# A change to a kernel

A Trainium2 kernel in raw Bass. Each change is traced through the code before it is run; then its result is given, and at the end why.

## The inputs

From the reference program:

~~~python
kernel_name = 'mk_adaln_d2_jaxref_r8_193ed4'
~~~

The reference program's inputs, by name, type and shape:

~~~text
L0_attn_x: float32 [4, 1024, 128]
L0_attn_Wk: float32 [128, 128]
L0_attn_bk: float32 [128]
L0_attn_Wv: float32 [128, 512]
L0_attn_bv: float32 [512]
L0_attn_Wf: float32 [512, 128]
L0_attn_bf: float32 [128]
L0_ffn_router_w: float32 [8, 128]
L0_ffn_router_bias: float32 [8]
L0_ffn_sw1: float32 [128, 256]
L0_ffn_sw3: float32 [128, 256]
L0_ffn_sw2: float32 [256, 128]
L0_ffn_ew1: float32 [8, 128, 128]
L0_ffn_ew2: float32 [8, 128, 128]
L0_c: float32 [4, 128]
L0_wmod: float32 [128, 768]
L1_attn_qkv_w: float32 [384, 128]
L1_attn_proj_w: float32 [128, 128]
L1_attn_proj_b: float32 [128]
L1_attn_curvature: float32 [1, 4, 1, 1]
L1_ffn_router_w: float32 [16, 128]
L1_ffn_bias: float32 [16]
L1_ffn_gate_w: float32 [16, 128, 128]
L1_ffn_up_w: float32 [16, 128, 128]
L1_ffn_down_w: float32 [16, 128, 128]
L1_ffn_sh_gate_w: float32 [128, 256]
L1_ffn_sh_up_w: float32 [128, 256]
L1_ffn_sh_down_w: float32 [256, 128]
L1_c: float32 [4, 128]
L1_wmod: float32 [128, 768]
~~~

## The kernel

This version passes the check below. Parts that the changes do not touch are left out, as marked.

~~~python
from contextlib import ExitStack
import numpy as np
import concourse.bass as bass
from concourse import mybir
P = 128
B, N, D = 4, 1024, 128
NT = N // P
CH = 512
NC = N // CH
HEADS, HD = 16, 8
# ... lines 11 to 16 stand in the diff
K_MAX, K_HYP = PAIRS + 3, PAIRS + 3 + 9
LN_EPS = 1e-5
MASK = -1e38
ARG_GAP = float(np.float32(1.0 + 1e-07) - np.float32(1.0))
# ... lines 21 to 24 left out
HEAD_ORDER = [12, 13, 14, 15, 4, 5, 10, 11, 0, 1, 2, 3, 6, 7, 8, 9]
F32, BF16 = mybir.dt.float32, mybir.dt.bfloat16
ALU, ACT, AX = mybir.AluOpType, mybir.ActivationFunctionType, mybir.AxisListType
STEPS = []
for _c in range(NC):
    for _kb in range(4 * (_c + 1)):
        _q0 = max(_c * CH, _kb * P)
        STEPS.append((_c, _kb, _q0, (_c + 1) * CH - _q0, _kb >= 4 * _c))
NS = len(STEPS)
PIECES = []
for _qb in range(NT):
    for _half in range(_qb // 4 + 1):
        _w = min(CH, (_qb + 1) * P - _half * CH)
        PIECES.append((_qb, _half * CH, _w, 2 * _qb + _half))
# ... lines 39 to 42 left out
def diagonals(g):
    return g // NS * sum(x[4] for x in STEPS) + sum(x[4] for x in STEPS[:g % NS])
def hyp_diagonals(k):
    return sum(STEPS[i // 2][4] for i in range(k))
# ... lines 47 to 52 left out
def piece_groups(l, u, chunks):
    groups = []
    for p, (qb, _, wd, _) in enumerate(PIECES):
        if qb // 4 in chunks:
            heads = max_heads(l, u)
            n = min(CH // wd, len(heads))
            groups += [(u, j, n, p) for j in heads[::n]]
# ... lines 60 to 62 left out
HYP_HALVES = 2 * NS
HYP_POS = [1 + k for k in range(HYP_HALVES)]
NOBODY = -1
def hyp_at(p):
    return HYP_POS.index(p) if p in HYP_POS else NOBODY
# ... lines 68 to 70 left out
STD_UNITS = (UNITS, UNITS - 1)
POSITIONS = (UNITS * NS, max(3 * NS, HYP_POS[-1] + 5) + 1)
# ... lines 73 to 83 left out
JOBS = [score_jobs(l) for l in range(2)]
# ... lines 85 to 89 left out
OUTS = [output_order(l) for l in range(2)]
def side_plan(l, more):
    plan = {p: [] for p in range(-1, POSITIONS[l] + 1)}
    def pieces(u, first, last, chunks=BOTH):
# ... lines 94 to 104 left out
    if l == 0:
# ... lines 106 to 110 left out
        for u in range(1, UNITS):
            first = NS * (u - 1)
# ... lines 113 to 143 left out
SIDE = {(l, more): side_plan(l, more) for l in range(2) for more in (False, True)}
# ... lines 145 to 169 left out
        self.first = [2 * NC + experts * c for c in range(NC)]
        self.last = [2 * NC + experts * (c + 1) - 1 for c in range(NC)]
# ... lines 172 to 175 left out
def adaln_kernel(nc, ins, out):
    with ExitStack() as ctx:
        def sb(name, shape, dt=F32):
            return ctx.enter_context(nc.sbuf_tensor(name, shape, dt))
        def sem(name):
            s = ctx.enter_context(nc.semaphore(name))
            loop_sems.append(s)
            return s
        loop_sems = []
        ps = ctx.enter_context(nc.psum_tensor("ps", [P, 8, CH], F32))
# ... lines 186 to 227 left out
        ones32 = sb("ones32", [P, 32])
# ... lines 229 to 243 left out
        pr = sb("pr", [P, 3, 4, CH])
        wb = sb("wb", [P, 2, 4, CH])
        osb = sb("osb", [P, 2, CH])
        rsb = sb("rsb", [P, 2, CH])
        on = sb("on", [P, UNITS, N])
# ... lines 249 to 255 left out
        wmod = [pr[:].rearrange("p a b c -> p (a b c)")[:, 6 * D * l:6 * D * (l + 1)] for l in range(2)]
# ... lines 257 to 259 left out
        gb = wb[:, 1]
        parts = wb[:].rearrange("p a b c -> p (a b c)").bitcast(BF16)[:, 0:6 * N].rearrange(
# ... lines 262 to 265 left out
        F = [wb[:, 1, 2:4].rearrange("p a n -> p (a n)"), on[:, 2, :]]
        squares = [rsb[:], pr[:, 0, 0:2]]
        cmpa = pr[:, 0].rearrange("p a b -> p (a b)")
# ... lines 269 to 272 left out
        def hyp_x(k):
            c, _, q0, wd, _ = STEPS[k // 2]
            return wb[:, 0, 2 * (k % 2):2 * (k % 2) + 2, q0 - c * CH:q0 - c * CH + wd]
        def hyp_z(b, k):
            c, _, q0, wd, _ = STEPS[k // 2]
# ... lines 278 to 283 stand in the diff
        tp = on[:, 3, CH + 256:CH + 256 + 96].bitcast(BF16).rearrange("p (t s i h) -> p t s i h", t=NT, s=2, i=3)
        tp9 = on[:, 1, 0:288].bitcast(BF16).rearrange("p (t s r) -> p t s r", t=NT, s=2)
        trow = [on[0:36, 3, 0:CH].bitcast(BF16), on[0:36, 2, 0:CH].bitcast(BF16)]
        nbc = on
# ... lines 288 to 290 left out
        gates_dram = nc.dram_tensor("gates_scratch", [2, NC, 16, CH], F32, kind="Internal").ap()
        qparts = nc.dram_tensor("qparts_scratch", [2, HD, 3, HEADS, N], BF16, kind="Internal").ap()
        kparts = nc.dram_tensor("kparts_scratch", [2, 3, HD, HEADS, N], BF16, kind="Internal").ap()
        s_first = ctx.enter_context(nc.semaphore("s_first"))
        s_late = ctx.enter_context(nc.semaphore("s_late"))
# ... lines 296 to 305 left out
        class Attn:
            def __init__(self, l):
                n = f"a{l}_"
# ... lines 309 to 314 left out
                self.ops = [sem(n + f"ops{u}") for u in range(UNITS)]
                self.maxrow = [sem(n + f"maxrow{u}") for u in range(UNITS)]
                self.side = sem(n + "side")
                self.side_out = sem(n + "side_out")
                self.nmp = sem(n + "nmp")
                self.scores = sem(n + "scores")
# ... lines 321 to 326 stand in the diff
                    self.on, self.gelu = sem(n + "on"), sem(n + "gelu")
                self.final = sem(n + "final")
                self.x = sem(n + "x")
        at = [Attn(0), Attn(1)]
        v_ones, tables = sem("v_ones"), sem("tables")
        gb_in = [sem(f"gb_in{r}") for r in range(4)]
        sq_ready, ss_ready, ss_cl = sem("sq_ready"), sem("ss_ready"), sem("ss_cl")
        norm_ready, factors, scaled = sem("norm_ready"), sem("factors"), sem("scaled")
        t_norms, t_col, t_sum, t_inv, t_chain, t_parts, t_ps, t_row, t_krow = (sem("t_" + n) for n in (
# ... lines 336 to 339 left out
        h_prod, h_arg, h_sq, h_root, h_sum, h_log, h_lin, h_score, h_sub, h_exp, h_cut, h_pv = (
            sem("h_" + n) for n in ("prod", "arg", "sq", "root", "sum", "log", "lin", "score", "sub", "exp", "cut",
                                    "pv"))
        y_turn, y_T = sem("y_turn"), sem("y_T")
        class FfnSems:
            def __init__(self, l):
                n = f"f{l}_"
# ... lines 347 to 356 left out
        x_for = [None, at[0].x, fs[0].x, None]
        def chunk(t, c):
            return t[:, c * CH:(c + 1) * CH]
        def tensor_program(pe, b):
            def turn_tiles(src, bank, done, first=None):
                for t in range(NT):
                    if first:
                        first(t)
# ... lines 365 to 367 left out
            def idle(bank, times):
                for _ in range(times):
# ... lines 370 to 380 left out
            def attention(l):
                a = at[l]
                more = b > 0 if l == 0 else b + 1 < B
# ... lines 384 to 392 left out
                if l:
# ... lines 394 to 401 left out
                    def head_sums(i, c):
                        pe.wait_ge(sq_ready, 2 * i + c + 1)
                        if i:
                            pe.wait_ge(a.proj_used, 3 + c)
                        pe.matmul(ps[:, (6 if i else 0) + c, :], w["heads8"][:], squares[i][:, c, :], start=True,
                                  stop=True).then_inc(ss_ready, 1)
# ... lines 408 to 442 left out
                def side_job(kind, g, what):
# ... lines 444 to 450 left out
                    if kind == "piece":
                        u, j0, heads, p = what
                        qb, k0, wd, _ = PIECES[p]
# ... lines 454 to 499 left out
                def take_banks():
# ... lines 501 to 509 left out
                    if n >= 2:
                        hyperbolic, i, pair = JOBS[l][n - 2]
                        if hyperbolic:
                            pe.wait_ge(h_arg, i + 1)
                        else:
                            pe.wait_ge(a.exps, 2 * i + pair + 1)
                    return 2 * (n % 2)
                def scores(g, extra):
                    u, s = divmod(g, NS)
                    c, kb, q0, wd, diag = STEPS[s]
                    k = K_MAX if has_max(l, u) else PAIRS
                    o0 = q0 - c * CH
# ... lines 522 to 526 left out
                    for pair in range(2):
                        bank = take_banks()
                        for j in range(2):
                            o = ps[:, bank + j, o0:o0 + wd]
                            mm = pe.matmul(o, kop[0:k, slot(l, u), 2 * pair + j, kb * P:(kb + 1) * P],
                                           qop[0:k, slot(l, u), 2 * pair + j, q0:q0 + wd], start=True, stop=True)
                            if j == 0 and extra and (pair or l == 0):
# ... lines 534 to 537 left out
                def hyp_scores(k):
                    c, kb, q0, wd, diag = STEPS[k // 2]
                    o0 = q0 - c * CH
# ... lines 541 to 543 left out
                    for j in range(2):
                        mm = pe.matmul(ps[:, bank + j, o0:o0 + wd],
                                       kop[0:K_HYP, slot(l, HYP_UNIT), 2 * (k % 2) + j, kb * P:(kb + 1) * P],
                                       qop[0:K_HYP, slot(l, HYP_UNIT), 2 * (k % 2) + j, q0:q0 + wd],
                                       start=True, stop=True)
                    mm.then_inc(h_prod, 1)
                def out_before(u, c):
                    same = [i for i, (_, v, d) in enumerate(OUTS[l]) if is_hyp(l, v) == is_hyp(l, u)
                            and (v, d) < (u, c)]
                    return max(same, default=-1) + 1
                def values(g, extra):
                    u, s = divmod(g, NS)
                    c, kb, q0, wd, diag = STEPS[s]
                    o0 = q0 - c * CH
                    last = kb == 4 * c + 3
                    if diag:
                        pe.wait_ge(a.cut, diagonals(g + 1))
                    else:
                        pe.wait_ge(a.exps, 2 * (g + 1))
                    if kb == 0:
                        if g == 0:
# ... lines 565 to 585 stand in the diff
                    if diag:
                        pe.wait_ge(h_cut, hyp_diagonals(k + 1))
                    else:
                        pe.wait_ge(h_exp, k + 1)
                    if kb == 0 and c and k % 2 == 0:
                        pe.wait_ge(a.o_out, out_before(HYP_UNIT, c))
                    z = hyp_z(b, k)
                    for i in range(2):
                        j = 2 * (k % 2) + i
                        h = 4 * HYP_UNIT + j
                        mm = pe.matmul(ps[32 * j:32 * j + 32, 5, o0:o0 + wd], vt[:, kb, 32 * h:32 * h + 32],
                                       z[:, i], start=kb == 0, stop=kb == 4 * c + 3, tile_position=(0, 32 * j))
                    mm.then_inc(h_pv, 1)
                def jobs_at(p):
                    return [x for x in SIDE[l, more][p] if x[1] is not None]
# ... lines 601 to 609 left out
                steps = STD_UNITS[l] * NS
                scores(0, [])
                for p in range(POSITIONS[l] + 1):
                    extra = jobs_at(p)
                    if p + 1 < steps:
# ... lines 615 to 620 stand in the diff
                        side_job(*x)
                    if l and hyp_at(p) != NOBODY:
                        hyp_scores(hyp_at(p))
                if l:
                    turns = [count("turn", (i, u, c)) for i, (_, u, c) in enumerate(OUTS[l])]
# ... lines 626 to 630 left out
                            mm.then_inc(y_turn, 1)
                    for c in range(NC):
                        pe.wait_ge(y_T, c + 1)
# ... lines 634 to 639 stand in the diff
                        pe.wait_ge(s_late, late)
                    for c in range(NC):
                        for u in range(UNITS):
                            pe.wait_ge(a.gelu, UNITS * c + u + 1)
                            mm = pe.matmul(ps[:, c, :], w["wf"][:, u, :], on[:, u, c * CH:(c + 1) * CH],
                                           start=u == 0, stop=u == UNITS - 1)
                        mm.then_inc(a.final, 1)
            def ffn(l, b, guest):
# ... lines 648 to 659 left out
                def up(i):
# ... lines 661 to 668 left out
                    elif i >= 2 and f.gated:
# ... lines 670 to 676 left out
                def down(i):
# ... lines 678 to 683 left out
                    pe.matmul(ps[:, c, :], wt, fh[:, i % 3, :], start=i < NC,
                              stop=i == f.last[c]).then_inc(g.down, 1)
# ... lines 686 to 701 left out
            first = Guest(attention(0))
# ... lines 703 to 710 left out
        def scalar_program(act, b):
# ... lines 712 to 726 left out
            def values_out():
                a = at[0]
# ... lines 729 to 732 left out
            def prepare():
                a = at[1]
                def square(i, c):
                    act.wait_ge(norm_ready, 2 * i + c + 1)
                    nc.scalar.activation(squares[i][:, c, :], chunk((on[:, 0, :], kT[:])[i], c),
                                         ACT.Square).then_inc(sq_ready, 1)
                def factor(i, c):
                    n = 2 * i + c
                    r = chunk(F[i], c)
                    act.wait_ge(ss_ready, n + 1)
# ... lines 743 to 755 left out
                nc.scalar.copy(tA, ps[:, 2, 0:64]).then_inc(t_col, 1)
# ... lines 757 to 772 left out
            def attention(l):
                a = at[l]
                more = l == 1 and b + 1 < B
                if l == 0:
                    exp_tables()
                def std0(c):
                    y = sd[:, 0, 4 * c:4 * c + 4]
                    act.wait_ge(ln_var[0], c + 1)
                    link(nc.scalar.activation(y, mv[:, 4 * c:4 * c + 4, 1], ACT.Ln, bias=consts[:, 0:1]))
# ... lines 782 to 788 stand in the diff
                    act.wait_ge(a.s_out, i + 1)
                    nc.scalar.activation(rsb[:, i % 2, :], rsb[:, i % 2, :], ACT.Exp, scale=-1.0).then_inc(a.rs, 1)
                def hyp_max_root(c):
                    z = nr[:, 0, :].rearrange("p (j q) -> p j q", q=NT)[:, :, 4 * c:4 * c + 4]
# ... lines 793 to 822 left out
                def std_exp(g):
                    u, s = divmod(g, NS)
                    c, kb, q0, wd, _ = STEPS[s]
                    o0 = q0 - c * CH
# ... lines 827 to 835 stand in the diff
                    hyp_max_root(0)
                    hyp_max(0)
                for p in range(POSITIONS[l]):
                    if p < steps:
                        std_exp(p)
                    if l:
                        if hyp_at(p - 4) != NOBODY:
                            hyp_exp(hyp_at(p - 4))
                        if hyp_at(p - 3) != NOBODY:
                            hyp_score(hyp_at(p - 3))
                        if hyp_at(p - 2) != NOBODY:
                            hyp_log(hyp_at(p - 2))
                        if hyp_at(p - 1) != NOBODY:
                            hyp_root(hyp_at(p - 1))
                        if ("maxima", None, (HYP_UNIT, (1,))) in SIDE[l, more][p]:
                            hyp_max_root(1)
                        if ("maxima1", None, (HYP_UNIT, (1,))) in SIDE[l, more][p]:
                            hyp_max(1)
                        for c in range(NC):
                            if ("stats0", None, (c,)) in SIDE[l, more][p]:
# ... lines 856 to 864 stand in the diff
                    for c in range(NC):
                        for u in range(UNITS):
                            act.wait_ge(a.on, NC * u + c + 1)
# ... lines 868 to 873 left out
            def ffn(l, guest):
# ... lines 875 to 879 left out
                for i, (kind, e, c) in enumerate(f.work):
# ... lines 881 to 887 left out
                    elif i >= 3:
# ... lines 889 to 895 left out
            first = Guest(values_out()) if b < B else nobody
            if b:
                layer_norm(3, b - 1)
                ffn(1, first)
            first.until(LAST)
# ... lines 901 to 908 left out
        def vector_program(dve, b):
# ... lines 910 to 914 left out
            def rstd(n, c):
# ... lines 916 to 918 left out
                link(nc.vector.scalar_tensor_tensor(out=z, in0=v, scalar=LN_EPS, in1=z, op0=ALU.add,
# ... lines 920 to 943 left out
            def operand_parts(l, first, p, src, r):
                done = at[l].parts
                nc.vector.tensor_copy(p[:, 0, :], src).then_inc(done, 1)
                dve.wait_ge(done, first + 1)
                link(nc.vector.tensor_tensor(r, src, p[:, 0, :], ALU.subtract))
                nc.vector.tensor_copy(p[:, 1, :], r).then_inc(done, 1)
                dve.wait_ge(done, first + 2)
                nc.vector.tensor_tensor(p[:, 2, :], r, p[:, 1, :], ALU.subtract).then_inc(done, 1)
                dve.wait_ge(done, first + 3)
            def prepare():
                a = at[1]
                q0 = on[:, 0, :]
                dsts = (q0, kT[:])
                dve.wait_ge(tables, 32)
                for i in range(2):
                    for c in range(NC):
# ... lines 960 to 964 left out
                        nc.vector.tensor_tensor(chunk(dsts[i], c), chunk(dsts[i], c), chunk(tmp, c),
                                                ALU.add).then_inc(norm_ready, 1)
# ... lines 967 to 976 left out
            def attention(l):
                a = at[l]
                more = b > 0 if l == 0 else b + 1 < B
# ... lines 980 to 1012 left out
                def hyp_maxima_sum(c):
                    z = of_hyp(nr[:, 0, :], c)
                    dve.wait_ge(hyp_s, 2 * c + 1)
                    nc.vector.tensor_tensor(z, z, of_hyp(nr[:, 1, :], c), ALU.add).then_inc(hyp_mx, 1)
# ... lines 1017 to 1022 left out
                def side_job(kind, g, what):
# ... lines 1024 to 1052 left out
                    if kind == "piece":
                        u, j0, heads, p = what
                        qb, k0, wd, col = PIECES[p]
                        ins_ = nc.vector.tensor_reduce(
                            mx[:, nth(l, u) % 2, j0:j0 + heads, qb, col % 2],
                            ps[:, bank, 0:heads * wd].rearrange("p (j n) -> p j n", j=heads), AX.X, ALU.max,
                            negate=True)
                    elif kind == "max":
# ... lines 1061 to 1070 left out
                    elif kind == "out":
# ... lines 1072 to 1075 left out
                    elif kind == "xT":
                        ins_ = nc.vector.tensor_copy(chunk(xT(b + 1), what[0]), ps[:, bank, :])
                    elif kind == "hT":
                        ins_ = nc.vector.tensor_scalar(chunk(hT(b + 1), what[0]), ps[:, bank, :],
                                                       mod[:, 0, 1, b + 1:b + 2], mod[:, 0, 0, b + 1:b + 2],
                                                       ALU.mult, ALU.add)
                    elif kind == "kp":
                        ins_ = nc.vector.tensor_scalar(chunk(kin, what[0]), ps[:, bank, :], cols[:, C_BK:C_BK + 1],
                                                       None, ALU.add)
                    else:
# ... lines 1086 to 1090 left out
                        y = kT[:].rearrange("p (t u j e) -> p t u j e", t=NT, u=UNITS, j=4)
# ... lines 1092 to 1095 left out
                def outputs_out(i):
                    _, u, c = OUTS[l][i]
                    if is_hyp(l, u):
                        dve.wait_ge(h_pv, 2 * (4 + 8 * c))
                    else:
                        dve.wait_ge(a.pv, NS * u + 4 + 8 * c)
                    if i >= 2:
                        if l:
                            dve.wait_ge(a.side, count("turn", (i - 2,) + OUTS[l][i - 2][1:]))
# ... lines 1105 to 1110 stand in the diff
                    bank = 2 * (JOBS[l].index((True, k, k % 2)) % 2)
                    if k >= 2:
                        dve.wait_ge(h_sum, k - 1)
                    dve.wait_ge(h_prod, k + 1)
                    nc.vector.tensor_scalar(hyp_x(k), ps[:, bank:bank + 2, o0:o0 + wd], -1.0, ARG_GAP, ALU.mult,
# ... lines 1116 to 1119 left out
                    nc.vector.scalar_tensor_tensor(out=hyp_z(b, k), in0=hyp_x(k), scalar=2.0, in1=hyp_x(k), op0=ALU.add,
                                                   op1=ALU.mult).then_inc(h_sq, 1)
                def hyp_shift(k):
                    c, kb, q0, wd, _ = STEPS[k // 2]
# ... lines 1124 to 1126 left out
                    nc.vector.tensor_tensor(z, z, nbc[:, j0:j0 + 2, q0:q0 + wd], ALU.add).then_inc(h_sub, 1)
                if l == 0:
# ... lines 1129 to 1132 left out
                    for kind, n, what in SIDE[l, more][-1]:
# ... lines 1134 to 1136 left out
                else:
                    for x in SIDE[l, more][-1]:
                        side_job(*x)
                for p in range(POSITIONS[l] + 1):
                    for i in range(len(OUTS[l])):
                        if OUTS[l][i][0] == p:
                            outputs_out(i)
# ... lines 1144 to 1154 stand in the diff
                for c in range(NC):
                    dve.wait_ge(a.final, c + 1)
                    y, res = ps[:, (2 if l else 0) + c, :], chunk(xT(b), c)
                    if l == 0:
                        if b:
                            dve.wait_ge(x_done, 32)
                        link(nc.vector.scalar_tensor_tensor(out=chunk(tmp, c), in0=y, scalar=cols[:, C_BF:C_BF + 1],
                                                            in1=chunk(hT(b), c), op0=ALU.add, op1=ALU.add))
                        nc.vector.scalar_tensor_tensor(out=res, in0=chunk(tmp, c), scalar=mod[:, l, j, b:b + 1],
                                                       in1=res, op0=ALU.mult, op1=ALU.add).then_inc(a.x, 1)
                    else:
                        link(nc.vector.tensor_scalar(chunk(tmp, c), y, cols[:, C_PB:C_PB + 1], None, ALU.add))
                        nc.vector.scalar_tensor_tensor(out=res, in0=chunk(tmp, c), scalar=mod[:, l, j, b:b + 1],
                                                       in1=res, op0=ALU.mult, op1=ALU.add).then_inc(a.x, 1)
            def top(dst, src, t_, T, E, k):
# ... lines 1170 to 1174 left out
                nc.vector.tensor_reduce(dst, a4, AX.X, ALU.add)
                link(nc.vector.tensor_reduce(t_, a4.rearrange("p t e f -> p t f e"), AX.X, ALU.add))
                link(nc.vector.tensor_tensor(dst, dst, t_, ALU.subtract))
                link(nc.vector.tensor_tensor(dst, dst, w["after"][:, 16 - E:16].unsqueeze(1).broadcast_to([P, T, E]),
                                             ALU.add))
                link(nc.vector.tensor_scalar(dst, dst, k - 0.5, None, ALU.is_lt))
            def route(l, c, stage):
                f, g = FFN[l], fs[l]
                E, T = f.experts, 4
                tiles = slice(T * c, T * c + T)
# ... lines 1185 to 1191 left out
                if stage == 0:
                    dve.wait_ge(g.score, 1)
                    link(nc.vector.tensor_scalar(s, s, 1.0, None, ALU.add))
                    link(nc.vector.reciprocal(s, s))
                    link(nc.vector.tensor_tensor(sb_, s, w[f"rbias{l}"][:].unsqueeze(1).broadcast_to([P, T, E]),
                                                 ALU.add))
                    if l:
# ... lines 1199 to 1205 left out
                        link(nc.vector.tensor_tensor(lg[:, 3, tiles, 0:4], z[:, :, :, 0], z[:, :, :, 1], ALU.add))
                elif stage == 1:
# ... lines 1208 to 1227 left out
                else:
# ... lines 1229 to 1232 left out
                    if l:
                        link(nc.vector.tensor_tensor(t0, t0, wide(rc), ALU.mult))
                        last = nc.vector.tensor_scalar(t0, t0, 2.5, None, ALU.mult)
                    else:
# ... lines 1237 to 1241 left out
                        last = nc.vector.tensor_tensor(t0, t0, m, ALU.add)
                    last.then_inc(g.parts, 1)
            def ffn(l, b, guest):
                f, g = FFN[l], fs[l]
                def update(c):
                    dve.wait_ge(g.down, f.last[c] + 1)
                    nc.vector.scalar_tensor_tensor(out=chunk(xT(b), c), in0=ps[:, c, :], scalar=mod[:, l, 5, b:b + 1],
                                                   in1=chunk(xT(b), c), op0=ALU.mult, op1=ALU.add).then_inc(g.x, 1)
# ... lines 1250 to 1252 left out
                for i, (kind, e, c) in enumerate(f.work):
# ... lines 1254 to 1270 left out
                    if i - f.first[0] < 4:
                        route(l, 1, i - f.first[0])
                    if i == f.last[0] + 2:
# ... lines 1274 to 1278 left out
            first = Guest(attention(0)) if b < B else nobody
            if b:
                layer_norm(3)
                first.until(-2)
                ffn(1, b - 1, first)
            first.until(LAST + 1)
# ... lines 1285 to 1297 left out
        def pool_program(pool, b):
            chain = [0]
            def products(l):
                f, g = FFN[l], fs[l]
                for i, (kind, e, c) in enumerate(f.work):
# ... lines 1303 to 1308 left out
                    elif f.gated:
# ... lines 1310 to 1312 left out
                        pool.wait_ge(g.down, i - 2)
                        nc.gpsimd.tensor_tensor(fh[:, i % 3, :], ft[i % 3], gb[:, n % 4, :],
                                                ALU.mult).then_inc(g.hid, 1)
# ... lines 1316 to 1325 stand in the diff
                    pool.wait_ge(h_exp, k + 1)
                    nc.gpsimd.affine_select(past, past, [[0, 2], [1, P]], ALU.is_ge, 0.0, base=0,
                                            channel_multiplier=-1).then_inc(h_cut, 1)
            def scale_out(u, c):
                i = NC * u + c
                pool.wait_ge(at[0].o_out, i + 1)
                pool.wait_ge(at[0].rs, i + 1)
                nc.gpsimd.tensor_tensor(on[:, u, c * CH:(c + 1) * CH], osb[:, i % 2, :], rsb[:, i % 2, :],
                                        ALU.mult).then_inc(at[0].on, 1)
            def rstd(n):
                for c in range(NC):
                    pool.wait_ge(ln_var[n], c + 1)
                    v = sd[:, 0, 4 * c:4 * c + 4]
                    nc.gpsimd.tensor_scalar(v, mv[:, 4 * c:4 * c + 4, 1], LN_EPS, None, ALU.add).then_inc(ln_eps, 1)
# ... lines 1340 to 1343 left out
            def geometry():
# ... lines 1345 to 1349 left out
                pool.wait_ge(t_col, 1)
                nc.gpsimd.tensor_tensor(tA.rearrange("p (n h) -> p n h", h=4), tA.rearrange("p (n h) -> p n h", h=4),
                                        hyp[:, 0:4].unsqueeze(1).broadcast_to([P, 16, 4]), ALU.add).then_inc(t_sum, 1)
# ... lines 1353 to 1358 left out
                link(nc.gpsimd.tensor_tensor(tT, tT, tU, ALU.add))
# ... lines 1360 to 1375 left out
                rstd(3)
                products(1)
            if b == B:
# ... lines 1379 to 1387 stand in the diff
            nc.gpsimd.memset(vt[:], 1.0).then_inc(v_ones, 1)
            rstd(1)
            products(0)
            rstd(2)
            geometry()
            for p in range(POSITIONS[1]):
                if p < STD_UNITS[1] * NS:
                    cut(1, p)
                if hyp_at(p - 4) != NOBODY:
                    hyp_cut(hyp_at(p - 4))
                k = hyp_at(p - 2)
                if k != NOBODY:
                    pool.wait_ge(h_log, k + 1)
                    for i in range(2):
                        j = 2 * (k % 2) + i
                        z = hyp_z(b, k)[:, i]
                        nc.gpsimd.tensor_scalar(z, z, hyp[:, 4 + j:5 + j], HYP_EPS, ALU.mult, ALU.add).then_inc(h_lin, 1)
                k = hyp_at(p - 1)
                if k != NOBODY:
                    pool.wait_ge(h_root, k + 1)
                    nc.gpsimd.tensor_tensor(hyp_z(b, k), hyp_z(b, k), hyp_x(k), ALU.add).then_inc(h_sum, 1)
        def sync_program(sp, b):
            def load_rows(l, u, side, i):
                heads = slice(4 * u, 4 * u + 4)
                if side:
                    src = kparts[l, :, :, heads, :].rearrange("i d h n -> (i d) (h n)").unsqueeze(1)
                    sp.dma_start(kop[0:PAIRS, slot(l, u), :, :].rearrange("p h n -> p (h n)"),
                                 src.broadcast_to([3 * HD, 3, 4 * N])).then_inc(at[l].ops[u], 16)
                else:
                    src = qparts[l, :, :, heads, :].rearrange("d i h n -> (d i) (h n)")
                    sp.dma_start(qop[24 * i:24 * i + 24, slot(l, u), :, :].rearrange("p h n -> p (h n)"),
                                 src).then_inc(at[l].ops[u], 16)
# ... lines 1420 to 1423 left out
            def store_heads(l, side, i, heads):
                dst = kparts[l, i] if side else qparts[l, :, i]
                return sp.dma_start(dst[:, heads].rearrange("d h n -> h d n"),
                                    parts[HD * heads.start:HD * heads.stop, side, i])
            def store_hyp(side):
                for i in range(3):
                    sp.wait_ge(at[1].parts, 3 * side + i + 1)
                    store_heads(1, side, i, slice(12, 16)).then_inc(hyp_stored[side], 16)
            def load_geometry():
                for op, rows, ready in ((qop, trow[0], t_row), (kop, trow[1], t_krow)):
                    sp.wait_ge(ready, 1)
                    sp.dma_start(op[TROW:TROW + 9, slot(1, HYP_UNIT), :, :], rows).then_inc(at[1].ops[HYP_UNIT], 16)
            def store_parts(l, side, first, p):
                for i in range(3):
                    sp.wait_ge(at[l].parts, first + i + 1)
                    dst = kparts[l, i] if side else qparts[l, :, i]
                    sp.dma_start(dst.rearrange("d h n -> h d n"), p[:, i]).then_inc(at[l].stored[side], 16)
            def gate_rows(l, guest):
                f, g = FFN[l], fs[l]
                guest.until(-2)
                for c in range(NC):
# ... lines 1445 to 1447 left out
                    for e in range(f.experts):
# ... lines 1449 to 1451 left out
                        sp.dma_start(gb[:, n % 4, :], gates_dram[l, c, e:e + 1, :].broadcast_to([P, CH])).then_inc(
                            gb_in[n % 4], 16)
                        guest.until(n)
            def operands0():
# ... lines 1456 to 1459 left out
                sp.wait_ge(at[0].stored[1], 48)
                load_rows(0, 0, 1, 0)
                yield 5
                sp.wait_ge(at[0].stored[0], 48)
# ... lines 1464 to 1470 left out
            def send_maxima(l, more, u, chunks):
                sp.wait_ge(at[l].side_out, side_count(l, more, "max", (u, chunks)))
                for i in range(3):
                    r = MAXROW + i
                    sp.dma_start(qop[r:r + 1, slot(l, u), :, :].rearrange("p j (q n) -> p (j q) n", n=P),
                                 mrow[32 * i:32 * i + 32, :]).then_inc(at[l].maxrow[u], 16)
            def store_out():
                for c in range(NC):
                    sp.wait_ge(at[0].side_out, side_count(0, True, "out", (c,)))
                    sp.dma_start(out[b - 1, c * CH:(c + 1) * CH, :].rearrange("(t p) d -> p t d", p=P),
                                 xn[:, 4 * c:4 * c + 4, :]).then_inc(x_done, 16)
            def spread_hyp_maxima(c):
                sp.wait_ge(at[1].side_out, side_count(1, b + 1 < B, "max", (HYP_UNIT, (c,))))
# ... lines 1484 to 1486 left out
                sp.dma_start(nbc[:, :, c * CH:(c + 1) * CH], rows.broadcast_to([P, 4, CH])).then_inc(hm_in[c], 16)
            nobody = Guest(iter(()))
            if b == B:
                gate_rows(1, nobody)
                for c in range(NC):
                    sp.wait_ge(x_out, c + 1)
                    sp.dma_start(out[b - 1, c * CH:(c + 1) * CH, :].rearrange("(t p) d -> p t d", p=P),
# ... lines 1494 to 1496 left out
            first = Guest(operands0())
            if b:
                gate_rows(1, first)
            first.until(LAST)
# ... lines 1501 to 1507 left out
            sp.wait_ge(at[0].pv, NS)
# ... lines 1509 to 1511 left out
            sp.wait_ge(at[0].x, NC)
            sp.dma_start(cos, ins["cos"]).then_inc(tables, 16)
            sp.dma_start(qop[MAXROW:MAXROW + 3, slot(1, HYP_UNIT), :, :], ins["onerow"]).then_inc(
                at[1].ops[HYP_UNIT], 16)
            sp.dma_start(sin, ins["sin"]).then_inc(tables, 16)
# ... lines 1517 to 1525 left out
            for side in range(2):
                for i in range(3):
                    store_heads(1, side, i, slice(0, 12)).then_inc(at[1].stored[side], 16)
            for u in (0, 1):
                for side in range(2):
                    if u == 0:
                        sp.wait_ge(at[1].stored[side], 48)
# ... lines 1533 to 1537 left out
            sp.wait_ge(at[1].pv, NS)
            load_unit(1, 2)
            send_maxima(1, b + 1 < B, 2, BOTH)
            if b:
                sp.wait_ge(x_done, 32)
        first_sem, last_sem = loop_sems[0].num, loop_sems[-1].num
# ... lines 1544 to 1554 stand in the diff
                sp.dma_start(xin[:], ins["x"][0].rearrange("(t p) d -> p t d", p=P)).then_inc(x_in, 16)
                sp.dma_start(curvb[:], ins["curv"].rearrange("(a e) -> a e", a=1).broadcast_to([P, 4])).then_inc(
                    s_first, 16)
                for dst, src in first_loads:
                    sp.dma_start(dst, src).then_inc(s_first, 16)
                for l, name in ((0, "L0_wmod"), (1, "L1_wmod")):
                    sp.dma_start(wmod[l], ins[name]).then_inc(s_mod, 16)
            @block.gpsimd
            def _(pool):
# ... lines 1564 to 1568 left out
                nc.gpsimd.memset(consts[:, 5:6], -NORM_EPS).then_inc(s_consts, 1)
                nc.gpsimd.memset(nm[:], 0.0)
                nc.gpsimd.memset(ones32[:], 1.0)
                nc.gpsimd.memset(kop[:], 1.0)
            @block.scalar
            def _(act):
# ... lines 1575 to 1577 left out
                nc.scalar.activation(w["c"][:], w["c"][:], ACT.Silu).then_inc(s_silu, 1)
                nc.scalar.preload_act_table_set("natural_log_exp_and_others")
                y = sd[:, 0, :]
                act.wait_ge(s_consts, 1)
# ... lines 1582 to 1590 left out
                for c in range(NC):
                    act.wait_ge(at[1].proj, c + 1)
                    nc.scalar.activation(chunk(kin, c), ps[:, 4 + c, :], ACT.Identity, bias=cols[:, C_BK:C_BK + 1])
            @block.tensor
            def _(pe):
# ... lines 1596 to 1601 left out
                pe.wait_ge(s_silu, 1)
                pe.wait_ge(s_mod, 32)
                for l in range(2):
# ... lines 1605 to 1607 left out
                    mm.then_inc(s_mm, 1)
# ... lines 1609 to 1618 left out
            def _(dve):
# ... lines 1620 to 1624 left out
                def modulation(l):
                    dve.wait_ge(s_mm, l + 1)
# ... lines 1627 to 1670 left out
        for b in range(B + 1):
            with nc.Block() as block:
                @block.sync
                def _(sp):
                    sync_program(sp, b)
                @block.tensor
                def _(pe):
                    tensor_program(pe, b)
                @block.scalar
                def _(act):
                    scalar_program(act, b)
                @block.vector
                def _(dve):
                    vector_program(dve, b)
                @block.gpsimd
                def _(pool):
                    pool_program(pool, b)
            next_batch()
def kernel(**inputs):
# ... lines 1690 to 1702 left out
    heads = np.array(HEAD_ORDER)[pos]
# ... lines 1704 to 1750 left out
~~~

## The check

Each version is built for the chip and then run in the instruction-level simulator with its race detector on. The run must end, and the outputs must be finite and agree with the reference within bounds. A version can fail by a data race, a semaphore race, a deadlock, NaN or inf, wrong values, a read of memory that it has not written, or a refusal by the build. The simulator fills memory that was never written with NaN and refuses most reads of bytes that still belong to an earlier tile.

## Change 1, to the kernel above

~~~diff
--- before.py
+++ after.py
@@ -11,6 +11,7 @@
 UNITS = HEADS // 4
 SLOTS = 3
 HYP_RING = 5
+RING0 = 5
 PAIRS = 3 * HD * 3
 MAXROW = PAIRS
 TROW = PAIRS + 3
@@ -278,6 +279,14 @@
             z = (hT(b).rearrange("p (j n) -> p j n", j=2), tmp.rearrange("p (j n) -> p j n", j=2), rsb[:],
                  wb[:, 1, 0:2], wb[:, 1, 2:4])[k % HYP_RING]
             return z[:, :, q0 - c * CH:q0 - c * CH + wd]
+        def probs(l, g):
+            if l:
+                return pr[:, g % 3]
+            return (pr[:, 0], pr[:, 1], pr[:, 2], wb[:, 0], wb[:, 1])[g % RING0]
+        def pair_halves(k, heads):
+            _, _, q0, wd, _ = STEPS[(2 * k + 1) % NS]
+            o0 = q0 % CH
+            return [probs(0, 2 * k + i)[:, heads, o0:o0 + wd] for i in range(2)]
         fa, fh = pr[:, 1, 0:3], pr[:, 2, 0:3]
         ft = (on[:, 0, 0:CH], on[:, 0, CH:2 * CH], pr[:, 1, 3])
         tA, tR, tT, tU = (on[:, 3, CH + 64 * i:CH + 64 * (i + 1)] for i in range(4))
@@ -321,6 +330,9 @@
                 self.exps = sem(n + "exps")
                 self.cut = sem(n + "cut")
                 self.pv = sem(n + "pv")
+                if l == 0:
+                    self.added = [sem(n + "added_dve"), sem(n + "added_pool")]
+                    self.sums = sem(n + "sums")
                 self.o_out = sem(n + "o_out")
                 if l == 0:
                     self.s_out, self.rs = sem(n + "s_out"), sem(n + "rs")
@@ -565,21 +577,25 @@
                             pe.wait_ge(a.v, NT if l == 0 else 2)
                         else:
                             pe.wait_ge(a.o_out, out_before(u, c))
-                            if l == 0:
-                                pe.wait_ge(a.s_out, NC * u + c)
                     for j in range(4):
                         h = 4 * u + j
                         mm = pe.matmul(ps[32 * j:32 * j + 32, 4, o0:o0 + wd], vt[:, kb, 32 * h:32 * h + 32],
-                                       pr[:, g % 3, j, o0:o0 + wd], start=kb == 0, stop=last,
+                                       probs(l, g)[:, j, o0:o0 + wd], start=kb == 0, stop=last,
                                        tile_position=(0, 32 * j))
-                        if l and j == 3:
-                            mm.then_inc(a.pv, 1)
-                    if l == 0:
-                        for j in range(4):
-                            mm = pe.matmul(ps[32 * j:32 * j + 32, 5, o0:o0 + wd], ones32[:],
-                                           pr[:, g % 3, j, o0:o0 + wd], start=kb == 0, stop=last,
-                                           tile_position=(0, 32 * j))
-                        mm.then_inc(a.pv, 1)
+                    mm.then_inc(a.pv, 1)
+                def sums(k):
+                    u, s = divmod(2 * k, NS)
+                    c, kb, q0, wd, _ = STEPS[s]
+                    o0 = q0 - c * CH
+                    pe.wait_ge(a.added[0], k + 1)
+                    pe.wait_ge(a.added[1], k + 1)
+                    if kb == 0 and k:
+                        pe.wait_ge(a.s_out, NC * u + c)
+                    for j in range(4):
+                        mm = pe.matmul(ps[32 * j:32 * j + 32, 5, o0:o0 + wd], ones32[:],
+                                       probs(0, 2 * k)[:, j, o0:o0 + wd], start=kb == 0, stop=kb == 4 * c + 2,
+                                       tile_position=(0, 32 * j))
+                    mm.then_inc(a.sums, 1)
                 def hyp_values(k):
                     c, kb, q0, wd, diag = STEPS[k // 2]
                     o0 = q0 - c * CH
@@ -615,6 +631,8 @@
                         scores(p + 1, extra)
                     if p < steps:
                         values(p, extra)
+                    if l == 0 and p % 2 and 3 <= p:
+                        sums((p - 3) // 2)
                     if l and hyp_at(p - 4) != NOBODY:
                         hyp_values(hyp_at(p - 4))
                     for x in extra:
@@ -634,6 +652,7 @@
                         pe.matmul(ps[:, 2 + c, :], w["proj"][:], chunk(hT(b), c), start=True,
                                   stop=True).then_inc(a.final, 1)
                 else:
+                    sums(NS * UNITS // 2 - 1)
                     pe.wait_ge(a.exps, 2 * NS * UNITS)
                     idle(2, 13)
                     if b == 0:
@@ -782,7 +801,7 @@
                     nc.scalar.activation(y, y, ACT.Exp, scale=-0.5).then_inc(ln_std[0], 1)
                 def sums_out(u, c):
                     i = NC * u + c
-                    act.wait_ge(a.pv, NS * u + 4 + 8 * c)
+                    act.wait_ge(a.sums, (NS * u + 4 + 8 * c) // 2)
                     if i >= 2:
                         act.wait_ge(a.on, i - 1)
                     nc.scalar.activation(rsb[:, i % 2, :], ps[:, 5, :], ACT.Ln).then_inc(a.s_out, 1)
@@ -827,9 +846,11 @@
                     for pair in range(2):
                         bank = 2 * (JOBS[l].index((False, g, pair)) % 2)
                         act.wait_ge(a.scores, 2 * g + pair + 1)
-                        if g >= 3:
+                        if l == 0 and g >= RING0:
+                            act.wait_ge(a.sums, (g - RING0) // 2 + 1)
+                        elif l and g >= 3:
                             act.wait_ge(a.pv, g - 2)
-                        nc.scalar.activation(pr[:, g % 3, 2 * pair:2 * pair + 2, o0:o0 + wd],
+                        nc.scalar.activation(probs(l, g)[:, 2 * pair:2 * pair + 2, o0:o0 + wd],
                                              ps[:, bank:bank + 2, o0:o0 + wd], ACT.Exp).then_inc(a.exps, 1)
                 steps = STD_UNITS[l] * NS
                 if l:
@@ -856,9 +877,9 @@
                                 std0(c)
                     else:
                         u, s = divmod(p, NS)
-                        if s == 4:
+                        if s == 6:
                             sums_out(u, 0)
-                        if s == 0 and u:
+                        if s == 2 and u:
                             sums_out(u - 1, 1)
                 if l == 0:
                     sums_out(UNITS - 1, 1)
@@ -1105,6 +1126,14 @@
                         else:
                             dve.wait_ge(a.on, i - 1)
                     nc.vector.tensor_copy(osb[:, i % 2, :], ps[:, 5 if is_hyp(l, u) else 4, :]).then_inc(a.o_out, 1)
+                def add_pair(k):
+                    even, odd = pair_halves(k, slice(0, 2))
+                    if STEPS[(2 * k + 1) % NS][4]:
+                        dve.wait_ge(a.cut, diagonals(2 * k + 2))
+                    else:
+                        dve.wait_ge(a.exps, 2 * (2 * k + 2))
+                    dve.wait_ge(a.pv, 2 * k + 1)
+                    nc.vector.tensor_tensor(even, even, odd, ALU.add).then_inc(a.added[0], 1)
                 def hyp_arg(k):
                     c, kb, q0, wd, _ = STEPS[k // 2]
                     o0 = q0 - c * CH
@@ -1144,11 +1173,14 @@
                     shift = hyp_at(p - 3) if l else NOBODY
                     if l and hyp_at(p - 1) != NOBODY:
                         hyp_arg(hyp_at(p - 1))
-                    first = len(SIDE[l, more][p]) // 2 if shift != NOBODY else 99
+                    adding = l == 0 and p and p % 2 == 0
+                    first = len(SIDE[l, more][p]) // 2 if shift != NOBODY or adding else 99
                     for x in SIDE[l, more][p][:first]:
                         side_job(*x)
                     if shift != NOBODY:
                         hyp_shift(shift)
+                    if adding:
+                        add_pair(p // 2 - 1)
                     for x in SIDE[l, more][p][first:]:
                         side_job(*x)
                 j = 2
@@ -1316,10 +1348,18 @@
             def cut(l, g):
                 c, kb, q0, wd, diag = STEPS[g % NS]
                 if diag:
-                    past = pr[:, g % 3, :, q0 - c * CH:q0 - c * CH + P]
+                    past = probs(l, g)[:, :, q0 - c * CH:q0 - c * CH + P]
                     pool.wait_ge(at[l].exps, 2 * (g + 1))
                     nc.gpsimd.affine_select(past, past, [[0, 4], [1, P]], ALU.is_ge, 0.0, base=0,
                                             channel_multiplier=-1).then_inc(at[l].cut, 1)
+            def add_pair(k):
+                even, odd = pair_halves(k, slice(2, 4))
+                if STEPS[(2 * k + 1) % NS][4]:
+                    pool.wait_ge(at[0].cut, diagonals(2 * k + 2))
+                else:
+                    pool.wait_ge(at[0].exps, 2 * (2 * k + 2))
+                pool.wait_ge(at[0].pv, 2 * k + 1)
+                nc.gpsimd.tensor_tensor(even, even, odd, ALU.add).then_inc(at[0].added[1], 1)
             def hyp_cut(k):
                 if STEPS[k // 2][4]:
                     past = hyp_z(b, k)[:, :, 0:P]
@@ -1379,9 +1419,11 @@
                 return
             for g in range(UNITS * NS):
                 cut(0, g)
-                if g % NS == 4:
+                if g % 2:
+                    add_pair(g // 2)
+                if g % NS == 6:
                     scale_out(g // NS, 0)
-                if g % NS == 0 and g:
+                if g % NS == 2 and g >= NS:
                     scale_out(g // NS - 1, 1)
             scale_out(UNITS - 1, 1)
             pool.wait_ge(at[0].pv, NS * UNITS)
@@ -1544,11 +1586,11 @@
         assert last_sem - first_sem + 1 == len(loop_sems)
         def next_batch():
             nc.all_engine_barrier(sems_to_clear=range(first_sem, last_sem + 1))
-        s_mod = ctx.enter_context(nc.semaphore("s_mod"))
-        s_silu = ctx.enter_context(nc.semaphore("s_silu"))
-        s_mm = ctx.enter_context(nc.semaphore("s_mm"))
+        s_mod = tables
+        s_silu = sq_ready
+        s_mm = ss_ready
         s_ready = ctx.enter_context(nc.semaphore("s_ready"))
-        s_consts = ctx.enter_context(nc.semaphore("s_consts"))
+        s_consts = t_col
         with nc.Block() as block:
             @block.sync
             def _(sp):
~~~

### Trace

1. Hunks in order.
 - `RING0 = 5` is new.
 - `probs(l, g)`: layer 0 uses five slots, `pr[:,0..2]`, `wb[:,0]`, `wb[:,1]`; layer 1 keeps `pr[:, g % 3]`. `pair_halves` gives views of two neighbouring steps.
 - Layer 0 gains `added[0]`, `added[1]` and `sums`.
 - Tensor: `values` writes bank 4 only and always increments `pv`; the `s_out` wait leaves it. New `sums(k)` writes bank 5. It is called at odd p from 3, and once after the loop.
 - Scalar: `sums_out` waits on `a.sums`; `std_exp` takes a ring wait on `sums`; `sums_out` moves from s = 4/0 to s = 6/2.
 - Vector: `add_pair` on heads 0-1 at even p, amid the side jobs.
 - Pool: `probs` in `cut`, `add_pair` on heads 2-3 at odd g, `scale_out` moved to 6/2.
 - Setup: `s_mod`, `s_silu`, `s_mm`, `s_consts` become `tables`, `sq_ready`, `ss_ready`, `t_col`.

2. Arithmetic. NS = 12: c = 0 has kb 0..3, all diagonal; c = 1 has kb 0..3 full and kb 4..7 diagonal. The pairs are (0,1), (2,3), (4,5), (6,7), (8,9), (10,11), and none crosses a chunk or mixes diagonal with full.
 For k = 0, even covers columns 0..511 and odd covers 128..511. `pair_halves` takes the odd's q0 = 128, wd = 384, and even gains odd there. Columns 0..127 hold even alone, which is right, since kb 1 adds nothing to them. For k = 5, q0 = 896, `q0 % CH` = 384, wd = 128.
 `sums` runs over the even's columns, starts at kb 0 and stops at kb 2 or 6, the last even steps. The denominator is the same sum in another order.

3. Are trip counts complete? Vector: p = 2..48 gives k = 0..23, as `range(POSITIONS[l] + 1)` reaches 48. Pool: g = 1..47 gives 0..23. Tensor: p = 3..47 gives 0..22, then `sums(NS * UNITS // 2 - 1)` is 23. All 24 match.

4. Does the add overwrite even while `values(2k)` still reads it? Both adders wait `pv` at 2k+1, and `pv` now rises once per step on the last of four matmuls, which complete in program order. The odd half is only read by both sides. Writes before the add: for diagonal pairs `cut` at `diagonals(2k + 2)` covers both cuts, and each cut waited `exps`; full pairs wait `exps` at 4k+4. Pool also waits on its own cut's semaphore, so the warning about Q7 cores not being ordered is met. Vector takes heads 0-1 and Pool 2-3, so their bytes are disjoint.

5. Ring reuse. `std_exp(g)` waits `sums` at (g-5)//2+1. For g = 5 it waits 1: slot 0 held step 0, last read by `sums(0)`. For g = 6 it waits 1: slot 1 held step 1, read by the two adds and `values(1)`; `sums(0)` waited both `added`, and is issued at p = 3 after `values(1)` on the in-order matmul queue. For g = 47 it waits 22: step 42 belongs to pair 21, and `sums(21)` makes the count 22. Each slot is free when rewritten.

6. Are the new slots in `wb` free at g = 3 and g = 4? `gb = wb[:, 1]` holds gate rows for the previous FFN, read by Pool in `products(1)`, before any `cut(0, g)`. `exp(3)` needs `scores(3)`, which Tensor issues at p = 2 after `values(1)`, and that waits `cut` from Pool; `down` also needs the products' outputs. Gate DMAs into `gb` are what those products waited for. `parts` lies on `wb` too; if layer 0 stages through it, `operands0` waits `stored[1]` and `stored[0]` at 48 before the operand loads that the scores need. `hyp_x`, `F` and the layer-1 use belong to later phases. The SP loads of `cos` follow `at[0].x`, which lies behind the last sums through `s_out`, `rs` and `on`. Hidden side-job lines could name `wb`; the printed ones do not.

7. Bank 5. `values` lost `pe.wait_ge(a.s_out, NC * u + c)`, but now touches only bank 4, read by `outputs_out` under `o_out`. `sums` has the same wait at kb 0. For k = 2 (c = 1) it waits 1, after `sums_out(0,0)`; for k = 6 it waits 2. `k = 0` has no wait, as the old first step had none, and it now comes after step 3. `sums_out(u, c)` waits (12u+4+8c)/2: 2 then 6, the last pair of each chunk. Bank 4 written beside reads of bank 5 is no collision.

8. Deadlock question: `exp(g)` waits for sums, which wait for adds. `sums(k)` is issued at p = 2k+3 behind `scores(2k+4)` and `values(2k+3)`; those need exps up to 2k+3 only, while the first exp needing `sums(k)` is 2k+5. There is no cycle.
 Vector at p = 2k+2 needs `values(2k)` and `cut(2k+1)`, or for a full pair the exps of step 2k+1; Tensor at p = 2k+2 reaches its side jobs without that add.
 Scalar at p = 6 waits `sums(1)`, issued at p = 5, needing Vector p = 4 and Pool g = 3. Pool at g = 6 waits `rs` 1 from that position; nothing before it needs a cut past 6.
 At u = 1, Scalar p = 14 waits `sums(5)`, issued at p = 13, and Pool at g = 14 has finished `cut(13)`. `sums(6)` at p = 15 waits `s_out` 2, given at p = 14.

9. Where do `outputs_out` positions lie? `OUTS` is built in left-out lines. `add_pair` at p = 12u+6 needs `values(12u+4)`, which needs the chunk-0 output, so that must stand at 12u+6 or earlier. Outputs precede the add at equal p. Those of Tensor's side jobs at 12u+4 that `scores` leaves over already stood behind that same `values`, which makes an early position likely; the printed lines do not prove it.

10. Setup semaphores. The four aliases are loop semaphores: `tables` rises by 32 from two SP DMAs, then batch 0's `dve.wait_ge(tables, 32)` would pass early unless cleared. `next_batch` is defined before the setup block and clears the whole loop range; setup already uses `at[1].proj`, a loop semaphore. Whether it is called between setup and batch 0 stands in left-out lines. The placement points to that call. Three semaphores added and four dropped leaves the total no worse. The new ones are made through `sem`, so the consecutive-number assert holds.

11. Legality. The new adds have SBUF operands starting at partition 0, of equal shape, fp32. Pool touches no PSUM. `sums` writes 32-partition slices with tile position (0, 32j).

12. Weighing: no printed line yields a fault. The riskiest new access is the in-place add into even, closed by `dve.wait_ge(a.pv, 2 * k + 1)` and its Pool twin, with the ring wait on `a.sums` behind it. What remains open is the clear after setup and the hidden output positions; both look favourable. The forecast is a pass.

Verdict before the run: it passes the check (chance of passing: 80 in 100).

### Result

The version passed the check. It also gave the right result on a Trainium2 chip.

## Why change 1 passed

A near version failed with a data race:

~~~text
RaceCondition: Single-core race (core 0)
READ(pr) without proper synchronization with prior op WRITE(pr) which is Activation instruction #27, but this READ is only synchronized with Activation instructions through #25.
Prior Instruction I-2984 : ACT Activation wait:S[a0_sums]>=1 out=[dt.float32@pr_set+4096:[[6144, 128], [1, 1024]]] in=[dt.float32@ps_set:[[4096, 128], [1, 1024]], 0, 1, 0] func=ActivationFunctionType.Exp  update:S[a0_exps]++1
[cut]
~~~

From that version to this one:

~~~diff
--- before.py
+++ after.py
@@ -281,5 +281,7 @@
             return z[:, :, q0 - c * CH:q0 - c * CH + wd]
         def probs(l, g):
-            return pr[:, g % 3] if l or g % RING0 < 3 else wb[:, g % RING0 - 3]
+            if l:
+                return pr[:, g % 3]
+            return (pr[:, 0], pr[:, 1], pr[:, 2], wb[:, 0], wb[:, 1])[g % RING0]
         def pair_halves(k, heads):
             _, _, q0, wd, _ = STEPS[(2 * k + 1) % NS]
~~~

The tightest place is the reuse of a layer 0 slot. `std_exp(g)` waits only for `(g - RING0) // 2 + 1` sums, so step g must land on the slot of step g - 5. The tuple indexed by `[g % RING0]` makes that so: step 5 gets `pr[:, 0]`, last used by step 0, which `sums(0)` has finished reading.

The near version picked by `g % RING0 < 3` but indexed `pr[:, g % 3]`. At g = 5 that is `pr[:, 2]`, still the slot of step 2. One sum frees only steps 0 and 1; step 2 is freed by `sums(1)`.

The message fits. The write waits `S[a0_sums]>=1`, which g = 5 and g = 6 both do. Offset 4096 of a 6144-element row is slot 2, heads 0 and 1, with `ps` read from its start, bank 0. That is step 5, pair 0; step 6 would have taken slot 0.

The reader is not named. It is likely Vector's `add_pair(1)`, which reads those two heads of step 2 and waits for cuts and `pv`, not for a later exp.

The rule comes from the code: the reuse wait must cover the step last in the slot that the ring index picks. On a chip step 2's probabilities could be overwritten before their sum; not run.

The trace in hindsight. The forecast was right. Step 5 decided it: "slot 0 held step 0" for g = 5 is true only with the `g % RING0` index, and the waits 1, 1 and 22 recount correctly at g = 5, 6 and 47. Step 4 closed the in-place add. 

Step 5 took the slot mapping as plain and did not stress that selection and index share a period, which is what the near version broke. Steps 6, 9 and 10 leaned on left-out lines: the side jobs and `parts`, the positions in `OUTS`, and the clear after setup. The pass shows that none of them fails the check; the right chip result covers that run only.

To carry over. When a buffer ring is lengthened and spread over two tensors, list the slot of each step for more than one turn, and check that the step last in that slot is the one the reuse wait covers.
